# A change to a kernel

A Trainium2 kernel in Tile. Each change is traced through the code before it is run; then its result is given, and at the end why.

## The inputs

From the reference program:

~~~python
kernel_name = 'mk_pixart_seq_d2_seqx_r4_8dd993'
~~~

The reference program's inputs, by name, type and shape:

~~~text
x: float32 [16, 256, 256]
cond_1024: float32 [16, 256]
ctx_768: float32 [16, 256, 192]
L0_xcond_ln1_w: float32 [256]
L0_xcond_ln1_b: float32 [256]
L0_xcond_g1_w: float32 [256, 256]
L0_xcond_g1_b: float32 [256]
L0_xcond_b1_w: float32 [256, 256]
L0_xcond_b1_b: float32 [256]
L0_xcond_ln2_w: float32 [256]
L0_xcond_ln2_b: float32 [256]
L0_xcond_g2_w: float32 [256, 256]
L0_xcond_g2_b: float32 [256]
L0_xcond_b2_w: float32 [256, 256]
L0_xcond_b2_b: float32 [256]
L0_xcond_sa_wq: float32 [256, 1024]
L0_xcond_sa_wkv: float32 [256, 2048]
L0_xcond_sa_wo: float32 [1024, 256]
L0_xcond_sa_bo: float32 [256]
L0_xcond_ca_lnc_w: float32 [192]
L0_xcond_ca_lnc_b: float32 [192]
L0_xcond_ca_wq: float32 [256, 1024]
L0_xcond_ca_wkv: float32 [192, 2048]
L0_xcond_ca_wo: float32 [1024, 256]
L0_xcond_ca_bo: float32 [256]
L0_xcond_ff_w1: float32 [256, 1024]
L0_xcond_ff_b1: float32 [1024]
L0_xcond_ff_w2: float32 [1024, 256]
L0_xcond_ff_b2: float32 [256]
L1_xcond_ln1_w: float32 [256]
L1_xcond_ln1_b: float32 [256]
L1_xcond_ln2_w: float32 [256]
L1_xcond_ln2_b: float32 [256]
L1_xcond_ln3_w: float32 [256]
L1_xcond_ln3_b: float32 [256]
L1_xcond_Wqkv: float32 [256, 768]
L1_xcond_bqkv: float32 [768]
L1_xcond_Wos: float32 [256, 256]
L1_xcond_bos: float32 [256]
L1_xcond_Wq: float32 [256, 256]
L1_xcond_bq: float32 [256]
L1_xcond_Wk: float32 [192, 256]
L1_xcond_bk: float32 [256]
L1_xcond_Wv: float32 [192, 256]
L1_xcond_bv: float32 [256]
L1_xcond_Woc: float32 [256, 256]
L1_xcond_boc: float32 [256]
L1_xcond_W1: float32 [256, 1024]
L1_xcond_b1: float32 [1024]
L1_xcond_W2: float32 [1024, 256]
L1_xcond_b2: float32 [256]
L1_xcond_Wmod: float32 [256, 1536]
L1_xcond_bmod: float32 [1536]
~~~

## The kernel

This version passes the check below. Parts that the changes do not touch are left out, as marked.

~~~python
from contextlib import ExitStack
import numpy as np
import concourse.bass as bass
import concourse.tile as tile
from concourse import mybir
from concourse.masks import make_identity
from concourse._compat import with_exitstack
F32 = mybir.dt.float32
I32 = mybir.dt.int32
AF = mybir.ActivationFunctionType
ALU = mybir.AluOpType
AX = mybir.AxisListType
P = 128
N = 256
D = 256
DC = 192
CW = 96
H = 16
EPS = 1e-5
NT = N // P
# ... lines 21 to 23 left out
S_BANKS = 4
# ... lines 25 to 33 left out
def fast(ctx: ExitStack, tc: tile.TileContext, a: dict, out: bass.AP, flag):
    nc = tc.nc
    NB = a["x"].shape[0]
# ... lines 37 to 40 left out
    work = ctx.enter_context(tc.tile_pool(name="work", bufs=2))
    stat = ctx.enter_context(tc.tile_pool(name="stat", bufs=4))
    psum = ctx.enter_context(tc.tile_pool(name="psum", bufs=1, space=bass.MemoryType.PSUM))
    banks = psum.tile([P, 8, 512], F32, name="banks")
    def bank(i, *inner):
        flat = banks[:, i, :]
        if len(inner) == 1:
            return flat[:, 0 : inner[0]]
        return flat[:, 0 : inner[0] * inner[1]].rearrange("p (a n) -> p a n", n=inner[1])
# ... lines 50 to 53 left out
    def product(out, lhsT, rhs, start, stop, **more):
        for g in range(4):
            cut = slice(32 * g, 32 * g + 32)
# ... lines 57 to 79 left out
        r, _, w = row_of[name]
# ... lines 81 to 97 left out
        for _ in range(n):
# ... lines 99 to 101 left out
    def condition():
# ... lines 103 to 111 left out
        pr = bank(4, n_rows)
# ... lines 113 to 116 left out
    def load_modulation(shift_w, scale_w, name, eng=nc.sync):
        w = wpool.tile([P, KC, 2, D], F32, tag="mod", name=f"mod_{name}", bufs=1)
        for s, src in enumerate((shift_w, scale_w)):
# ... lines 120 to 123 left out
        addend = stat.tile([P, KC, NB], F32, tag="add", name=f"add_{name}", bufs=4)
# ... lines 125 to 133 left out
    def modulation(name, at, w, silu, *vectors):
        pm = bank(at, P)
# ... lines 136 to 142 left out
        nc.scalar.copy(flat, pm)
        transpose_condition(1, silu)
        turned = bank(at - 1, P)
        nc.tensor.transpose(turned, flat, ident)
        return factors(name, turned.rearrange("p (s c b) -> p s c b", s=2, b=32)[:, :, :, 0:NB], *vectors)
    def modulation_turned(name, of, at, w, *vectors):
        pm = bank(at, P)
# ... lines 150 to 156 left out
        nc.scalar.copy(flat, pm)
# ... lines 158 to 166 left out
    def modulation_in_strips(name, of, at, w, *vectors):
        pm = bank(at, P)
# ... lines 169 to 175 left out
        nc.scalar.copy(flat, pm)
        def later(at):
            turned = bank(at, P)
# ... lines 179 to 190 left out
        at = 2 * (i - 1) * D
# ... lines 192 to 204 left out
    def wtile(shape, tag, name, bufs=1):
        return wpool.tile(shape, F32, tag=tag, name=name, bufs=bufs)
    def load_layer0_attention(kind, part, between=None):
        halves = [slice(i * 512, (i + 1) * 512) for i in range(4)]
        wkv_src = chunked(a[f"{kind}_wkv"])
        w = {}
        if part in ("first", "last"):
            i = ("first", "last").index(part)
            wk, wq = (wtile([P, 2, 512], f"w{n}{i}", f"w{n}{i}_{kind}") for n in "kq")
            nc.sync.dma_start(out=wk, in_=wkv_src[:, :, halves[i]])
            nc.sync.dma_start(out=wq, in_=chunked(a[f"{kind}_wq"])[:, :, halves[i]])
            w[f"wk{i}"], w[f"wq{i}"] = wk, wq
            if between is not None and i == 0:
                between()
        if part == "values":
            w["wv"] = wtile([P, 2, H * 64], "wv", f"wv_{kind}")
            for i in range(2):
                nc.sync.dma_start(out=w["wv"][:, :, halves[i]], in_=wkv_src[:, :, halves[2 + i]])
        if part == "early":
# ... lines 224 to 227 left out
    def load_layer1_self(part):
        if part != "early":
            return {}
        w = wtile([P, KC, 3 * D], "wv", "wqkv_b")
# ... lines 232 to 234 left out
        return {"wq": w[:, :, 0:D], "wk": w[:, :, D : 2 * D], "wv": w[:, :, 2 * D :], "wo": wo,
# ... lines 236 to 238 left out
    def load_layer1_cross(part):
        if part != "early":
# ... lines 241 to 244 left out
        wv = wtile([P, 2, D], "wk1", "wv_c")
        nc.sync.dma_start(out=wv, in_=chunked(a["Wv_filled"]))
        wo = wtile([P, KC, D], "wo", "wo_b2", 2)
        nc.sync.dma_start(out=wo, in_=chunked(a["L1_xcond_Woc"]))
        return {"wq": wqk[:, 0], "wk": wqk[:, 1], "wv": wv, "wo": wo,
# ... lines 250 to 252 left out
    def load_ffn(w1n, w2n, b1n, b2n, key, part):
        if part in ("first", "last"):
            i = ("first", "last").index(part)
# ... lines 256 to 258 left out
        if part == "early":
# ... lines 260 to 264 left out
    def zero_values():
        i = len(wide_v)
        wide_v.append(work.tile([P, NT, 8, 64], F32, tag="v", name=f"wide_v{i}"))
# ... lines 268 to 329 left out
    def affine(pt, cw, scale, bias, tag, name, eng=nc.gpsimd, bufs=2):
        dst = work.tile([cw, 2, N], F32, tag=tag, name=name, bufs=bufs)
        nc.scalar.activation(dst[:, 0, :], pt[:, 0, :], AF.Identity, bias=bias(0), scale=scale(0))
        if eng is nc.scalar:
            nc.scalar.activation(dst[:, 1, :], pt[:, 1, :], AF.Identity, bias=bias(1), scale=scale(1))
        else:
            eng.tensor_scalar(dst[:, 1, :], pt[:, 1, :], scale(1), bias(1), ALU.mult, ALU.add)
        return dst
    ctx_tiles = {}
    def load_ctx(job):
        b, key = job["b"], job["key"]
        if job["layer"] == 0:
# ... lines 342 to 344 left out
        else:
            job["kT"] = work.tile([P, 2, N], F32, tag="cT", name=f"cT_{key}")
            nc.sync.dma_start(out=job["kT"], in_=a["ctx_turned"][b].rearrange("(c p) n -> p c n", p=P))
    def prepare_moments(job):
        job["moments"] = moments(xs[job["b"]], job["key"])
    def prepare_norm(job):
        job["turned"] = turn(normalized(xs[job["b"]], job.pop("moments"), D, job["key"]), 4, job["key"])
        add_bias(job)
    def add_bias(job):
        x = xs[job["b"]]
        for t in range(NT):
            nc.gpsimd.tensor_tensor(x[:, t, :], x[:, t, :], job["phase"]["w"]["bo"], ALU.add)
    def context_moments(job):
        if job["cross"] and job["layer"] == 0:
            job["cmoments"] = moments(ctx_tiles[job["key"]], f"c{job['key']}")
    def prepare_context(job):
        if job["cross"] and job["layer"] == 0:
            key = job["key"]
            found = job.pop("cmoments")
            job["cturned"] = turn_context(normalized(ctx_tiles.pop(key), found, DC, f"c{key}"), f"c{key}")
    def prepare_fetch(job):
        job["hraw"] = fetched(job.pop("turned"), 4, job["key"])
        if "cturned" in job:
            job["craw"] = fetched_context(job.pop("cturned"), f"c{job['key']}")
    def prepare_input(job, eng=nc.gpsimd):
        b, key = job["b"], job["key"]
        factor, addend = job["phase"]["mod"]
        tag, bufs = ("qk", 4) if job["kind"] == "ffn" and b % 4 >= 2 else ("hT", 2)
        job["hT"] = hT = affine(
            job.pop("hraw"), P,
            lambda c: factor[:, c, b : b + 1], lambda c: addend[:, c, b : b + 1], tag, f"hT_{key}",
            nc.vector if b == 0 and job["p"] == 0 else eng, bufs,
        )
        if not job["cross"]:
            job["kT"] = hT
        elif job["layer"] == 0:
            job["kT"] = affine(
                job.pop("craw"), P,
                lambda c: column("L0_xcond_ca_lnc_w", c), lambda c: column("L0_xcond_ca_lnc_b", c),
                "cT", f"cT_{key}",
# ... lines 385 to 408 stand in the diff
            if len(wide_v) < 2:
                zero_values()
            job["v"] = wide_v[job["b"] % 2]
        pv = bank(at, NT, D)[:, t, :]
        for k in range(2):
            product(pv, kT[:, k, t * P : (t + 1) * P], w["wv"][:, k, :], k == 0, k == 1)
        nc.vector.tensor_tensor(
            job["v"][:, t].rearrange("p q (r e) -> p q r e", e=16)[:, :, 0:4:3, :],
# ... lines 417 to 431 stand in the diff
        pq = bank(first_bank + half, 2, N)
        for k in range(1 if cross else 2):
            product(
                pq[:, 1, :], w[f"wk{u // 2}"][:, k, at : at + P], job["kT"][:, k, :],
                k == 0 and not cross, k == 1 or cross,
            )
        for k in range(2):
            product(pq[:, 0, :], w[f"wq{u // 2}"][:, k, at : at + P], job["hT"][:, k, :], k == 0, k == 1)
        turns = []
        for s in range(2):
            m = work.tile([P, 2, N], F32, tag=f"m{s}", name=f"m{s}_{key}_{u}_{half}")
            nc.vector.tensor_tensor(m, pq, rope[:, s : s + 1, :].to_broadcast([P, 2, N]), ALU.mult)
            turns.append(m)
        job["turns"].append(turns)
        if half == 1:
            (even_cos, even_sin), (odd_cos, odd_sin) = job["turns"]
            job["turns"] = []
            for out, (x, y) in enumerate(((even_cos, odd_sin), (odd_cos, even_sin))):
                r = work.tile([P, 2, N], F32, tag="qk", name=f"qk_{key}_{u}_{out}", bufs=4)
                nc.gpsimd.tensor_tensor(r, x, y, (ALU.subtract, ALU.add)[out])
                job["qk"].setdefault(u, []).append(r)
    def stage_a(job, c, at):
        w, key = job["phase"]["w"], job["key"]
        cut = slice(c * P, (c + 1) * P)
        pq = bank(at, 2, N)
        for s, (wt, src) in enumerate(((w["wq"], job["hT"]), (w["wk"], job["kT"]))):
            for k in range(2):
                product(pq[:, s, :], wt[:, k, cut], src[:, k, :], k == 0, k == 1)
        q = work.tile([P, N], F32, tag="ctx", name=f"q_{key}_{c}")
        nc.vector.tensor_scalar(q, pq[:, 0, :], w["bq"](c), None, ALU.add)
        k1 = work.tile([P, 2, N], F32, tag=("both", "squares")[c], name=f"k_{key}_{c}", bufs=1)
        nc.vector.scalar_tensor_tensor(
            k1, pq[:, 1:2, :].to_broadcast([P, 2, N]), w["bk"](c),
            mask[:, 0:2].rearrange("p (e o) -> p e o", o=1).to_broadcast([P, 2, N]), ALU.add, ALU.mult,
        )
# ... lines 467 to 502 stand in the diff
            job["squares"].rearrange("p b k -> p (b k)"), job.pop("both").rearrange("p h n -> p (h n)")
        )
    def stage_reduce(job, u):
        if u == 0:
            job["rows"] = work.tile([P, 4, 32], F32, tag="inv", name=f"rows_{job['key']}")
        nc.vector.tensor_reduce(job["rows"][:, u, :], job.pop("squares"), AX.X, ALU.add)
    def sum_up(job, at):
        key = job["key"]
        total = bank(at, 32)
        product(total, job.pop("rows").rearrange("p u b -> p (u b)"), fold, True, True)
# ... lines 513 to 516 left out
        nc.sync.dma_start(out=sums_seen[n].rearrange("u h (b i) -> (u h b) i", i=32), in_=r)
        spread = job["spread"] = work.tile([P, 4, N], F32, tag="spread", name=f"spread_{key}", bufs=1)
        for h in range(4):
            nc.sync.dma_start(
                out=spread[32 * h : 32 * h + 32], in_=sums_seen[n][:, h, :].partition_broadcast(32)
            )
    def scale(job):
        spread = job.pop("spread")
        for u in range(4):
            part = job["raw"][u]
# ... lines 527 to 540 stand in the diff
            job["halves"].append(work.tile([P, 4, N], F32, tag="part", name=f"raw_{key}_{u}", bufs=4))
        raw = job["halves"][-1][:, 2 * (u % 2) : 2 * (u % 2) + 2, :]
# ... lines 543 to 555 stand in the diff
            job["sums"] = work.tile([P, N], F32, tag="inv", name=f"sums_{key}")
        raw, sums = job["parts"][0][:, c, :], job["sums"]
        if e == 0:
            nc.scalar.activation(raw, o, AF.Copy, scale=mask[:, 0:1])
        else:
            nc.vector.scalar_tensor_tensor(raw, o, mask[:, 1:2], raw, ALU.mult, ALU.add)
        eighth = mask[:, 4 - 2 * e + c : 5 - 2 * e + c]
        if c == 0 and e == 0:
            nc.scalar.activation(sums, o, AF.Copy, scale=eighth)
        else:
            nc.vector.scalar_tensor_tensor(sums, o, eighth, sums, ALU.mult, ALU.add)
# ... lines 567 to 572 left out
    def invert(job):
        r = job["inverse"] = job.pop("sums")
        nc.vector.reciprocal(r, r)
    def normalize(job):
        key, r = job["key"], job["inverse"]
        part = job["parts"][0]
        spread = work.tile([P, 4, N], F32, tag="spread", name=f"spread_{key}", bufs=1)
        for c in range(2):
            nc.vector.stream_shuffle(spread[:, c, :], r, [16 + 8 * c] * 16 + [8 * c] * 16)
            nc.gpsimd.tensor_tensor(part[:, c, :], part[:, c, :], spread[:, c, :], ALU.mult)
    def ffn_products(job, u, at):
        w = job["phase"]["w"]
        ph = job["ph"] = bank(at, 2, N)
# ... lines 586 to 591 left out
    def ffn_hidden(job, u):
        w, key = job["phase"]["w"], job["key"]
        if "ph" not in job:
            ffn_products(job, u, next_bank())
        ph = job.pop("ph")
        if job["b"] % 4 < 2 and u == 0:
            whole = work.tile([P, 2, 4, N], F32, tag="v", name=f"g_{key}")
            job["halves"] = [whole[:, 0], whole[:, 1]]
        elif job["b"] % 4 >= 2 and u % 2 == 0:
            job["halves"].append(work.tile([P, 4, N], F32, tag="part", name=f"g_{key}_{u}", bufs=4))
        g = job["halves"][u // 2][:, 2 * (u % 2) : 2 * (u % 2) + 2, :]
        for c in range(2):
            nc.scalar.activation(g[:, c, :], ph[:, c, :], AF.Gelu, bias=column(w["b1"], 2 * u + c))
        job["parts"].append(g)
# ... lines 606 to 615 left out
    def fold_input(pair, eng):
        first, second = pair
        b = [[job["hT"][:, k, :] for job in pair] for k in range(KC)]
        if first["b"] % 4 == 0:
            halves = [work.tile([P, 2, N], F32, tag="cT", name=f"inner{i}_{first['key']}") for i in range(2)]
            t1, t2, t3, t4 = (halves[i // 2][:, i % 2, :] for i in range(4))
# ... lines 622 to 629 left out
    def gelu(job, out, src, c):
        nc.scalar.activation(out, src, AF.Gelu, bias=column(job["phase"]["w"]["b1"], c))
    def block_products(job, out, m, start):
        half = job["b"] % 2
        for c in range(2):
            at = (2 * half + c) * P
            product(
                out[:, c, :], job["phase"]["input_w"][m][:, at : at + P], job["inner"][m], start and c == 0, True,
                skip_group_check=True,
            )
    def pair_hidden(job, pair, part):
        key, half = job["key"], job["b"] % 2
# ... lines 642 to 649 stand in the diff
            nc.scalar.copy(copy, x)
            nc.vector.tensor_tensor(six, y, copy, ALU.add)
            if half == 0:
                for one in pair:
                    if one["b"] % 4 < 2:
                        g = work.tile([P, 2, 4, N], F32, tag="v", name=f"g_{one['key']}")
                        one["halves"] = [g[:, 0], g[:, 1]]
                    else:
                        one["halves"] = [
                            work.tile([P, 4, N], F32, tag="part", name=f"g{i}_{one['key']}", bufs=4) for i in range(2)
# ... lines 660 to 667 stand in the diff
            block_products(job, y, 7, False)
            for c in range(2):
                gelu(job, top[:, c, :], x[:, c, :], 2 * half + c)
            nc.vector.tensor_tensor(seven, y, copy, ALU.add)
            nc.vector.tensor_tensor(bottom2, z, seven, ALU.add)
        else:
            block_products(job, y, 4, False)
            block_products(job, z, 3, False)
            for c in range(2):
                gelu(job, bottom2[:, c, :], bottom2[:, c, :], 4 + 2 * half + c)
            nc.vector.tensor_tensor(bottom, y, copy, ALU.add)
            nc.vector.tensor_tensor(top2, z, six, ALU.add)
            for c in range(2):
                gelu(job, bottom[:, c, :], bottom[:, c, :], 4 + 2 * half + c)
            for c in range(2):
                gelu(job, top2[:, c, :], top2[:, c, :], 2 * half + c)
# ... lines 684 to 692 left out
    def fold_hidden(job, eng, *which):
        a = [[job["halves"][k][:, :, t * P : (t + 1) * P] for k in range(2)] for t in range(2)]
# ... lines 695 to 700 left out
    def output_products(job, *which):
        if "at" not in job:
            job["at"] = [bank(next_bank(), 4, P) for _ in range(2)]
        first, second = job["at"]
        places = {2: first[:, 0], 3: first[:, 1], 4: first[:, 2], 1: first[:, 3],
                  5: second[:, 0], 6: second[:, 1], 7: second[:, 2]}
        for m in which:
            for c in range(4):
                product(places[m], job["folded"][m][:, c, :], job["phase"]["output_w"][m][:, c, :], c == 0, c == 3)
# ... lines 710 to 727 left out
    def finish_last(job):
        first, second, third = (bank(next_bank(), 4, P) for _ in range(3))
        places = {2: first[:, 0], 4: first[:, 1], 7: first[:, 2], 1: first[:, 3],
                  5: second[:, 0], 6: second[:, 1], 3: third[:, 0]}
        for m in (1, 2, 4, 7, 5, 6, 3):
            for c in range(4):
                product(places[m], job["folded"][m][:, c, :], job["phase"]["output_w"][m][:, c, :], c == 0, c == 3)
# ... lines 735 to 756 left out
    def fold_inner(job, eng, *which):
        a = [[job["halves"][k][:, :, t * P : (t + 1) * P] for k in range(2)] for t in range(2)]
        folded = job.setdefault("folded", {3: a[0][0], 4: a[1][1]})
        sums = {5: (a[0][0], a[0][1], ALU.add), 2: (a[1][0], a[1][1], ALU.add), 1: (a[0][0], a[1][1], ALU.add),
                7: (a[0][1], a[1][1], ALU.subtract), 6: (a[1][0], a[0][0], ALU.subtract)}
        for m in which:
            folded[m] = work.tile([P, 4, P], F32, tag="folded", name=f"folded_{job['key']}_{m}", bufs=5)
            eng.tensor_tensor(folded[m], *sums[m])
    def finish_folded(job, at):
        x, weights, hidden = xs[job["b"]], job["phase"]["folded"], job.pop("folded")
        hurry = len(at) == 3
        first, second, third = (bank(i, 4, P) for i in (at if hurry else (*at, at[1])))
        places = {5: first[:, 0], 2: first[:, 1], 4: first[:, 2], 3: first[:, 3],
                  1: third[:, 0], 7: second[:, 1], 6: second[:, 2]}
        for m in (3, 6, 4, 5, 2, 1, 7) if hurry else places:
            for c in range(4):
                product(places[m], hidden[m][:, c, :], weights[m][:, c, :], c == 0, c == 3)
# ... lines 774 to 785 left out
    def finish(job, at, tiles=(0, 1)):
        b, key, w = job["b"], job["key"], job["phase"]["w"]
        wt = w["wo"]
        n = 2 * len(job["parts"])
        py = bank(at, NT, D)
        for t in tiles:
            for c in range(n):
                product(
                    py[:, t, :], job["parts"][c // 2][:, c % 2, t * P : (t + 1) * P], wt[:, c, :],
# ... lines 795 to 800 left out
    def look_outside():
        worst = const.tile([P, 4], F32, name="worst")
        every = wtile([P, 2, 2 * NB * 16 * N // P], "wv", "every")
# ... lines 804 to 813 left out
    def count_outside():
        pw = bank(next_bank(), 4)[0:1]
# ... lines 816 to 819 left out
    phases = [
        {"layer": 0, "kind": "attn", "cross": False, "load": lambda part: load_layer0_attention("sa", part, load_first),
         "mod_load": lambda: layer0_modulation(1)},
        {"layer": 0, "kind": "attn", "cross": True, "load": lambda part: load_layer0_attention("ca", part), "mod_load": None},
        {"layer": 0, "kind": "ffn", "cross": False, "mod_load": lambda: layer0_modulation(2),
         "load": lambda part: load_ffn("L0_xcond_ff_w1", "L0_xcond_ff_w2", "L0_xcond_ff_b1", "L0_xcond_ff_b2", "a", part)},
        {"layer": 1, "kind": "attn", "cross": False, "load": load_layer1_self, "mod_load": lambda: layer1_modulation(1)},
        {"layer": 1, "kind": "attn", "cross": True, "load": load_layer1_cross, "mod_load": lambda: layer1_modulation(2)},
        {"layer": 1, "kind": "ffn", "cross": False, "mod_load": lambda: layer1_modulation(3),
         "load": lambda part: load_ffn("L1_xcond_W1", "L1_xcond_W2", "L1_xcond_b1", "L1_xcond_b2", "b", part)},
# ... lines 830 to 837 left out
    def load_phase(p, part):
        ph = phases[p]
        if part == "early" and ph["layer"] == 0 and p > 0:
            ph["make_mod"] = ph["mod_load"]() if ph["mod_load"] else lambda at: phases[p - 1]["mod"]
        ph.setdefault("w", {}).update(ph["load"](part))
    jobs, steps = [], []
    for p, ph in enumerate(phases):
        for b in range(NB):
            job = {"phase": ph, "p": p, "layer": ph["layer"], "kind": ph["kind"], "cross": ph["cross"], "b": b,
                   "key": f"{p}_{b}", "index": len(jobs), "qk": {}, "pr": {}, "turns": [], "raw": [], "parts": [], "halves": [],
                   "last": p == len(phases) - 1}
            steps += [(len(jobs), s) for s in range(4 if ph["kind"] == "ffn" else 2)]
            jobs.append(job)
    def attention(i, layer):
        if i < len(steps):
            j, s = steps[i]
            if jobs[j]["kind"] == "attn" and jobs[j]["layer"] == layer:
                return jobs[j], s
        return None
    def scores(i):
        at0, at1 = attention(i, 0), attention(i, 1)
        if at0:
            for e in range(2):
                stage_s(at0[0], 2 * at0[1] + e, 4 * e)
        if at1:
            for e in range(2):
# ... lines 864 to 871 stand in the diff
    phases[0]["make_mod"] = phases[0]["mod_load"]()
    load_x(0)
    nc.sync.dma_start(out=rows, in_=a["rows"])
    for part in ("first", "last", "early"):
        load_phase(0, part)
    for b in range(3, NB):
        load_x(b)
    silu = condition()
    jobs[0]["hraw"] = banks[:, 6:8, 0:N]
# ... lines 881 to 890 left out
    for e in range(2):
        for half in range(2):
            rotary((jobs[0], 0), e, half)
# ... lines 894 to 903 left out
    for i, (j, s) in enumerate(steps):
        job = jobs[j]
        ffn, layer0 = job["kind"] == "ffn", job["layer"] == 0
        prev = jobs[j - 1] if j else None
        nxt, after, third = (jobs[j + n] if j + n < len(jobs) else None for n in (1, 2, 3))
        late = prev if not ffn else jobs[j - 2] if prev["kind"] == "ffn" else None
        if late is not None and (late["kind"] == "ffn" or late["layer"] == 1):
            late = None
        make_mod = None
        more = job["p"] + 1 < len(phases)
        if s == 1 and job["b"] == (3 if ffn else 1) and more:
            load_phase(job["p"] + 1, "early")
            if job["layer"] == 1:
                for part in ("first", "last"):
                    load_phase(job["p"] + 1, part)
        leaving = layer0 and not ffn and job["b"] == NB - 1
        if layer0 and not ffn and job["b"] == NB - 2 and s == 1:
# ... lines 921 to 923 left out
        if layer0 and not ffn and s == 1 and job["b"] == 2:
            make_mod = phases[job["p"] + 1]
        if layer0 and not ffn and s == 1 and job["b"] == 3:
# ... lines 927 to 929 left out
        if ffn and layer0 and job["b"] in (2, 5, 8):
# ... lines 931 to 935 left out
        for job_ahead, layer in ((third, 0), (after, 1)):
            if s == 0 and job_ahead is not None and job_ahead["cross"] and job_ahead["layer"] == layer:
                load_ctx(job_ahead)
        if ffn:
            b = job["b"]
            ending = layer0 and b >= NB - 2
# ... lines 942 to 947 left out
            if b == 0 and s == (1 if layer0 else 0):
                prepare_moments(third)
            if b == 2 and s == 0 and layer0:
# ... lines 951 to 955 left out
            if s == 0:
                if b == 0 and layer0:
                    sum_up(prev, next_bank())
                elif b == 0:
                    invert(prev)
                    third["turned"] = turn(
                        normalized(xs[third["b"]], third.pop("moments"), D, third["key"]), 4, third["key"]
# ... lines 963 to 965 left out
                if b == 1 and not layer0:
                    finish(jobs[j - 2], next_bank())
                if after is not None and not (b == 0 and layer0):
# ... lines 969 to 971 left out
            if s == 1:
                if layer0 and b in (3, 6, 9):
# ... lines 974 to 977 left out
                if 2 <= b < NB - 2:
                    prepare_input(after, nc.scalar)
                    if b % 2 == 1 and (b < NB - 4 or not layer0):
# ... lines 981 to 985 left out
            if s == 2:
                if b == 0 and layer0:
                    prepare_norm(third)
                    prepare_fetch(after)
                if b == 1:
                    fold_output_weights(job["phase"], nc.vector)
                    if not layer0:
                        show_sums(jobs[j - 2])
                        for one in jobs[j + 1 : j + 3]:
                            prepare_input(one, nc.scalar)
# ... lines 996 to 998 left out
            if s == 3:
# ... lines 1000 to 1008 left out
                then = attention(i + 1, 1)
                if then:
                    stage_a(then[0], 0, next_bank())
                    for t in range(NT):
                        layer1_values(then[0], next_bank(), t)
                if b == 1 and layer0:
                    for one in jobs[j + 1 : j + 3]:
                        prepare_input(one, nc.scalar)
                elif ending:
                    prepare_input(after)
                if b == 0 and layer0:
                    scale(prev)
                elif b == 1:
                    fold_input(jobs[j + 1 : j + 3], nc.vector)
        elif layer0:
# ... lines 1024 to 1034 stand in the diff
            if late is not None and s == 0:
# ... lines 1036 to 1049 stand in the diff
                if then:
                    finish_folded(late, (4, 5))
                else:
                    finish(late, 7)
            if late is not None and s == 0:
                scale(late)
                if nxt["kind"] == "attn":
                    fold_inner(late, nc.gpsimd, 5, 2, 1)
            if nxt["kind"] == "attn" and s == 0:
                layer0_values(nxt)
# ... lines 1060 to 1063 left out
            else:
# ... lines 1065 to 1067 left out
                if job["b"] == 0:
                    fold_weights(job["phase"])
        else:
            then = attention(i + 1, 1)
# ... lines 1072 to 1074 left out
            if then:
                stage_a(then[0], then[1], at)
# ... lines 1077 to 1090 left out
            else:
                prepare_norm(third)
                prepare_input(after)
                if job["cross"] and job["b"] == 5:
# ... lines 1095 to 1105 left out
def general(ctx: ExitStack, tc: tile.TileContext, a: dict, out: bass.AP):
    nc = tc.nc
    NB = a["x"].shape[0]
# ... lines 1109 to 1112 left out
    work = ctx.enter_context(tc.tile_pool(name="work", bufs=2))
    stat = ctx.enter_context(tc.tile_pool(name="stat", bufs=4))
    psum = ctx.enter_context(tc.tile_pool(name="psum", bufs=3, space=bass.MemoryType.PSUM))
# ... lines 1116 to 1118 left out
    def evacuate(dst, src):
        flip[0] ^= 1
        if flip[0]:
            nc.scalar.copy(dst, src)
# ... lines 1123 to 1151 left out
        for key, src in (
            ("q1", a["L1_xcond_bqkv"][0:D]), ("k1", a["L1_xcond_bqkv"][D : 2 * D]),
            ("q2", a["L1_xcond_bq"]), ("k2", a["L1_xcond_bk"]),
        ):
# ... lines 1156 to 1161 left out
        r, _, w = row_of[name]
# ... lines 1163 to 1173 left out
    for s, src in enumerate((cond, silu)):
# ... lines 1175 to 1177 left out
    pr = ps([P, n_rows], "p_rows")
    nc.tensor.transpose(pr, rows, ident[:n_rows, :n_rows])
    nc.vector.tensor_copy(cols, pr)
# ... lines 1181 to 1185 left out
    def modulation(name, which, w, ln_w, ln_b, shift_b, scale_b):
# ... lines 1187 to 1196 left out
        for m in range(KC):
            one = stat.tile([P, NB], F32, tag="one", name=f"one_{name}_{m}")
            nc.vector.tensor_scalar(one, pm[:, 1, m, :], scale_b(m), 1.0, ALU.add, ALU.add)
            nc.vector.tensor_scalar(factor[:, m, :], one, ln_w(m), None, ALU.mult)
            nc.vector.tensor_scalar(one, one, ln_b(m), None, ALU.mult)
            nc.vector.scalar_tensor_tensor(addend[:, m, :], pm[:, 0, m, :], shift_b(m), one, ALU.add, ALU.add)
# ... lines 1203 to 1211 left out
        at = 2 * (i - 1) * D
# ... lines 1213 to 1222 left out
    def load_x(b):
        t = resid.tile([P, NT, D], F32, tag=f"x{b}", name=f"x{b}")
        nc.sync.dma_start(out=t, in_=a["x"][b].rearrange("(t p) d -> p t d", p=P))
        xs.append(t)
# ... lines 1227 to 1234 left out
    def load_layer0_attention(kind):
        pre = f"L0_xcond_{kind}_"
        kp = P if kind == "sa" else CW
        wq = wtile([P, KC, H * 64], "wq", f"wq_{kind}")
        wkv = wtile([kp, 2, 2 * H * 64], "wkv", f"wkv_{kind}")
        wo = wtile([P, 8, D], "wo", f"wo_{kind}")
        for half in range(2):
            cut = slice(half * 512, (half + 1) * 512)
            nc.sync.dma_start(out=wq[:, :, cut], in_=chunked(a[pre + "wq"])[:, :, cut])
            nc.sync.dma_start(out=wkv[:, :, cut], in_=chunked(a[pre + "wkv"], kp)[:, :, cut])
            cut = slice(1024 + half * 512, 1024 + (half + 1) * 512)
            nc.sync.dma_start(out=wkv[:, :, cut], in_=chunked(a[pre + "wkv"], kp)[:, :, cut])
        nc.sync.dma_start(out=wo, in_=chunked(a[pre + "wo"]))
        return {"wq": wq, "wk": wkv, "wv": wkv[:, :, H * 64 :], "wo": wo,
# ... lines 1249 to 1256 left out
    def load_layer1_self():
        raw = wtile([P, KC, 3 * D], "wkv", "wqkv_b")
        nc.sync.dma_start(out=raw, in_=chunked(a["L1_xcond_Wqkv"]))
        wide = wtile([P, 2, KC, H * 32], "wq", "wide_b1")
# ... lines 1261 to 1264 left out
        return {"wq": wide[:, 0], "wk": wide[:, 1], "wv": raw[:, :, 2 * D :], "wo": wo,
                "bo": broadcast_row(a["L1_xcond_bos"], "bo", "bo_b1"),
                "bv": broadcast_row(a["L1_xcond_bqkv"][2 * D : 3 * D], "bv", "bv_b1"), "bias": ("q1", "k1")}
    def load_layer1_cross():
# ... lines 1269 to 1272 left out
        wide = wtile([P, 2, 2, H * 32], "wq", "wide_b2")
# ... lines 1274 to 1277 left out
        return {"wq": wide[:, 0], "wk": wide[0:CW, 1], "wv": raw[0:CW, 2], "wo": wo,
# ... lines 1279 to 1311 left out
    def affine(pt, cw, scale, bias, tag, name):
        dst = work.tile([cw, 2, N], F32, tag=tag, name=name)
        nc.scalar.activation(dst[:, 0, :], pt[:, 0, :], AF.Identity, bias=bias(0), scale=scale(0))
        nc.vector.tensor_scalar(dst[:, 1, :], pt[:, 1, :], scale(1), bias(1), ALU.mult, ALU.add)
# ... lines 1316 to 1320 left out
        ctx_tiles[job["key"]] = t
    def prepare(job):
        b, key, w = job["b"], job["key"], job["phase"]["w"]
# ... lines 1324 to 1333 left out
        kT, kp = hT, P
        if job["cross"]:
            kp = CW
            src = ctx_tiles.pop(key)
            if job["layer"] == 0:
                pt = transposed(normalized(src, DC, f"c{key}"), CW, f"cT_{key}")
                kT = affine(
# ... lines 1341 to 1343 left out
            else:
                kT = work.tile([CW, 2, N], F32, tag="cT", name=f"cT_{key}")
# ... lines 1346 to 1348 left out
        if job["layer"] == 0:
            for half in range(2):
                v = work.tile([P, NT, 512], F32, tag="v", name=f"v_{key}_{half}", bufs=3)
                for t in range(NT):
                    pv = ps([P, 512], f"p_v_{key}_{half}_{t}")
# ... lines 1354 to 1360 left out
        else:
            v = work.tile([P, NT, D], F32, tag="v", name=f"v_{key}", bufs=3)
            pv = ps([P, NT, D], f"p_v_{key}")
# ... lines 1364 to 1373 left out
        w, key = job["phase"]["w"], job["key"]
# ... lines 1375 to 1383 left out
        key = job["key"]
# ... lines 1385 to 1405 left out
    def stage_s(job, u):
        key = job["key"]
        qk, at, hd = job["qk"].pop(u)
        step = 64 if job["layer"] == 0 else 32
        pr = work.tile([P, 2, NT, N], F32, tag="pr", name=f"pr_{key}_{u}", bufs=3)
        top = stat.tile([P, 2, NT], F32, tag="top", name=f"top_{key}_{u}")
        total = stat.tile([P, 2, NT], F32, tag="total", name=f"total_{key}_{u}")
        for j in range(2):
            r = at + j * step
            sc = psum.tile([P, NT, N], F32, tag="s", name=f"p_s_{key}_{u}_{j}", bufs=S_BANKS)
# ... lines 1416 to 1429 left out
    def stage_t(job, u):
        key = job["key"]
        pr, inv = job["soft"].pop(u)
        prTs = []
        for j in range(2):
            pt = psum.tile([P, 2, N], F32, tag="t", name=f"p_t_{key}_{u}_{j}", bufs=2)
            for c in range(2):
                for t in range(NT):
                    nc.tensor.transpose(
                        pt[:, c, t * P : (t + 1) * P], pr[:, j, t, c * P : (c + 1) * P], ident
                    )
            prT = work.tile([P, 2, N], F32, tag="prT", name=f"prT_{key}_{u}_{j}", bufs=3)
            evacuate(prT, pt)
            prTs.append(prT)
        job["prT"][u] = (prTs, inv)
    def stage_o(job, u):
        key = job["key"]
        hd = 64 if job["layer"] == 0 else 16
        prTs, inv = job["prT"].pop(u)
        per = 512 // hd if job["layer"] == 0 else H
# ... lines 1450 to 1460 left out
        if u % units == 0:
            job["o"].append(work.tile([P, NT, 2 * units * hd], F32, tag="o", name=f"o_{key}_{u}", bufs=3))
# ... lines 1463 to 1468 left out
        b, key = job["b"], job["key"]
        py = ps([P, NT, D], f"p_y_{key}")
# ... lines 1471 to 1477 left out
    def finish_attention(job):
        key = job["key"]
        n = 8 if job["layer"] == 0 else 2
        parts = []
        for i in range(n // 2):
            src = job["o"][i // 2][:, :, (i % 2) * 2 * P : (i % 2 + 1) * 2 * P]
            oT = work.tile([P, 2, N], F32, tag="part", name=f"oT_{key}_{i}", bufs=6)
# ... lines 1485 to 1488 left out
        w, key = job["phase"]["w"], job["key"]
        ph = ps([P, 2, N], f"p_h_{key}_{u}")
        g = work.tile([P, 2, N], F32, tag="part", name=f"g_{key}_{u}", bufs=6)
# ... lines 1492 to 1551 left out
        job = jobs[j]
# ... lines 1553 to 1627 left out
~~~

## The check

Each version is built for the chip and then run in the instruction-level simulator with its race detector on. The run must end, and the outputs must be finite and agree with the reference within bounds. A version can fail by a data race, a semaphore race, a deadlock, NaN or inf, wrong values, a read of memory that it has not written, or a refusal by the build. The simulator fills memory that was never written with NaN and refuses most reads of bytes that still belong to an earlier tile. Tile gives a tile its slot at its first write; tiles of one tag take their slots in the order in which the code first writes them, while other ready work may be reordered; a deadlock over slots is found when the kernel is built.

## Change 1, to the kernel above

~~~diff
--- before.py
+++ after.py
@@ -385,24 +385,32 @@
             )
     def layer0_values(job):
         w, key, kT = job["phase"]["w"], job["key"], job["kT"]
-        job["v"] = work.tile([P, NT, H * 64], F32, tag="v", name=f"v_{key}")
+        v = job["v"] = work.tile([P, NT, H * 64], F32, tag="v", name=f"v_{key}")
         halves = [slice(half * 512, (half + 1) * 512) for half in range(2)]
-        places = [[bank(6 - 2 * t + half, 512) for half in range(2)] for t in range(NT)]
-        for t in range(NT):
+        places = [[bank(4 + 2 * t + half, 512) for half in range(2)] for t in range(NT)]
+        for t in (1, 0):
             for pv, cut in zip(places[t], halves):
                 for k in range(1 if job["cross"] else 2):
                     product(pv, kT[:, k, t * P : (t + 1) * P], w["wv"][:, k, cut], k == 0, k == 1)
-        for t in range(NT if job["cross"] else 0):
-            for g in range(2):
-                for half, (pv, cut) in enumerate(zip(places[t], halves)):
-                    r, m = slice(64 * half, 64 * half + 64), slice(64 * g, 64 * g + 64)
-                    nc.tensor.matmul(
-                        pv[m], kT[r, 1, t * P + 64 * g : t * P + 64 * g + 64], w["wv"][r, 1, cut],
-                        start=False, stop=True,
-                    )
-        for t in range(NT):
-            for pv, cut in zip(places[t], halves):
-                nc.scalar.copy(job["v"][:, t, cut], pv)
+        if not job["cross"]:
+            for t in (1, 0):
+                for pv, cut in zip(places[t], halves):
+                    nc.scalar.copy(v[:, t, cut], pv)
+            return
+        for part in (slice(0, 256), slice(256, 512)):
+            for i in range(2):
+                for g in range(2):
+                    for half, t in ((0, 0), (0, 1), (1, 0), (1, 1)):
+                        r, at = 64 * half + 32 * ((t + i) % 2), t * P + 64 * g
+                        nc.tensor.matmul(
+                            places[t][half][64 * g : 64 * g + 64, part], kT[r : r + 32, 1, at : at + 64],
+                            w["wv"][r : r + 32, 1, half * 512 + part.start : half * 512 + part.stop],
+                            start=False, stop=(i == 1),
+                        )
+        for part in (slice(0, 256), slice(256, 512)):
+            nc.scalar.copy(
+                v.rearrange("p t (half c) -> p (t half) c", c=512)[:, :, part], banks[:, 4:8, part]
+            )
     def layer1_values(job, at, t):
         w, kT = job["phase"]["w"], job["kT"]
         if t == 0:
@@ -417,15 +425,17 @@
             pv.rearrange("p (q r e) -> p q r e", r=2, e=16),
             w["bv"].rearrange("p (q r e) -> p q r e", r=2, e=16), ALU.add,
         )
-    def start_keys(job, u, at):
-        for g in range(2):
-            for half in range(2):
-                col = (2 * (u % 2) + half) * P + 64 * g
-                r, m = slice(64 * half, 64 * half + 64), slice(64 * g, 64 * g + 64)
-                nc.tensor.matmul(
-                    bank(at + half, 2, N)[m, 1, :], job["phase"]["w"][f"wk{u // 2}"][r, 1, col : col + 64],
-                    job["kT"][r, 1, :], start=True, stop=False,
-                )
+    def start_keys(job, s):
+        for i in range(2):
+            for g in range(2):
+                for e, half in ((0, 0), (1, 0), (0, 1), (1, 1)):
+                    col = (2 * e + half) * P + 64 * g
+                    r = 64 * half + 32 * ((e + i) % 2)
+                    nc.tensor.matmul(
+                        bank(2 * e + half, 2, N)[64 * g : 64 * g + 64, 1, :],
+                        job["phase"]["w"][f"wk{s}"][r : r + 32, 1, col : col + 64], job["kT"][r : r + 32, 1, :],
+                        start=(i == 0), stop=False,
+                    )
     def stage_rotary(job, u, half, first_bank):
         w, key, cross = job["phase"]["w"], job["key"], job["cross"]
         at = (2 * (u % 2) + half) * P
@@ -467,36 +477,33 @@
         for e in range(2):
             job["qk"][2 * c + e] = (q, k1[:, e, :])
     def stage_s(job, u, at):
-        key = job["key"]
+        key, layer0 = job["key"], job["layer"] == 0
         pair = job["qk"].pop(u)
         for t in range(NT):
-            for half in range(2 if job["layer"] == 0 else 1):
+            for half in range(2 if layer0 else 1):
                 for g, h in [(g, h) for g in range(2) for h in range(4)]:
                     r = slice(32 * h, 32 * h + 32)
                     keys = slice(t * P + 64 * g, t * P + 64 * g + 64)
-                    if job["layer"] == 0:
+                    if layer0:
                         lhs, rhs = pair[half][r, 1, keys], pair[half][r, 0, :]
                     else:
                         lhs, rhs = pair[1][r, keys], pair[0][r, :]
                     nc.tensor.matmul(
                         banks[64 * g : 64 * g + 64, at + h, t * N : (t + 1) * N], lhs, rhs,
-                        start=(half == 0), stop=(half == 1 or job["layer"] == 1),
+                        start=(half == 0), stop=(half == 1 or not layer0),
                     )
-        prs = []
-        for p in range(2):
-            pr = work.tile([P, 2, NT, N], F32, tag="pr", name=f"pr_{key}_{u}_{p}", bufs=4)
-            sc = banks[:, at + 2 * p : at + 2 * p + 2, :].rearrange("p h (t n) -> p h t n", n=N)
-            parts = 2 if job["layer"] == 1 and u % 2 == 0 and p == 0 else 1
-            for i in range(parts):
-                one = slice(i, i + 1) if parts == 2 else slice(0, 2)
-                nc.scalar.activation(pr[:, one], sc[:, one], AF.Exp, scale=0.125 if job["layer"] == 0 else 0.25)
-            prs.append(pr)
-        job["pr"][u] = prs
-    def stage_t(job, u, p):
-        pr = job["pr"][u][p]
-        if p == 0:
-            job["both"] = work.tile([P, 4, N], F32, tag="both", name=f"both_{job['key']}_{u}", bufs=1)
-        nc.vector.tensor_tensor(job["both"][:, 2 * p : 2 * p + 2, :], pr[:, :, 0, :], pr[:, :, 1, :], ALU.add)
+        pr = job["pr"][u] = work.tile([P, 4, NT, N], F32, tag="pr", name=f"pr_{key}_{u}")
+        sc = banks[:, at : at + 4, :].rearrange("p h (t n) -> p h t n", n=N)
+        if layer0:
+            for t in range(NT):
+                nc.scalar.activation(pr[:, :, t, :], sc[:, :, t, :], AF.Exp, scale=0.125)
+        else:
+            for one in [slice(0, 1), slice(1, 2), slice(2, 4)] if u % 2 == 0 else [slice(0, 2), slice(2, 4)]:
+                nc.scalar.activation(pr[:, one], sc[:, one], AF.Exp, scale=0.25)
+    def stage_t(job, u):
+        pr = job["pr"][u]
+        job["both"] = work.tile([P, 4, N], F32, tag="both", name=f"both_{job['key']}_{u}", bufs=1)
+        nc.vector.tensor_tensor(job["both"], pr[:, :, 0, :], pr[:, :, 1, :], ALU.add)
     def stage_turn(job, u):
         job["squares"] = work.tile([P, 32, 32], F32, tag="squares", name=f"squares_{job['key']}_{u}", bufs=1)
         nc.vector.transpose(
@@ -527,14 +534,14 @@
             nc.gpsimd.tensor_tensor(part, part, spread[:, u : u + 1, :].to_broadcast([P, 2, N]), ALU.mult)
             job["parts"].append(part)
     def layer0_sums(job, u, at):
-        key, v, prs = job["key"], job["v"], job["pr"].pop(u)
+        key, v, pr = job["key"], job["v"], job["pr"].pop(u)
         o = bank(at, 2, N)
         for half in range(2):
             for t in range(NT):
                 for h in range(4):
                     col = (4 * u + h) * 64 + 32 * half
                     nc.tensor.matmul(
-                        o[32 * h : 32 * h + 32, half, :], v[:, t, col : col + 32], prs[h // 2][:, h % 2, t, :],
+                        o[32 * h : 32 * h + 32, half, :], v[:, t, col : col + 32], pr[:, h, t, :],
                         start=(t == 0), stop=(t == NT - 1),
                     )
         if u % 2 == 0:
@@ -543,13 +550,13 @@
         nc.scalar.copy(raw, o)
         job["raw"].append(raw)
     def layer1_sums(job, c, e, at):
-        key, v, prs = job["key"], job["v"], job["pr"].pop(2 * c + e)
+        key, v, pr = job["key"], job["v"], job["pr"].pop(2 * c + e)
         o = bank(at, N)
         for t in range(NT):
             for h in range(4):
                 nc.tensor.matmul(
                     o[32 * h : 32 * h + 32], v[:, t, 4 * c + h, 32 * e : 32 * e + 32],
-                    prs[h // 2][:, h % 2, t, :], start=(t == 0), stop=(t == NT - 1),
+                    pr[:, h, t, :], start=(t == 0), stop=(t == NT - 1),
                 )
         if c == 0 and e == 0:
             job["parts"].append(work.tile([P, 4, N], F32, tag="part", name=f"oT_{key}", bufs=4)[:, 0:2, :])
@@ -642,8 +649,8 @@
         mine = slice(2 * half, 2 * half + 2)
         if part == 0:
             job["places"] = x, y, z = [bank(next_bank(), 2, N) for _ in range(3)]
-            job["sums"] = [work.tile([P, 2, 2, N], F32, tag="pr", name=f"sums{i}_{key}", bufs=4) for i in range(2)]
-            copy, six = (job["sums"][0][:, i] for i in range(2))
+            job["sums"] = work.tile([P, 4, 2, N], F32, tag="pr", name=f"sums_{key}")
+            copy, six = (job["sums"][:, 2 * i : 2 * i + 2, 0, :] for i in range(2))
             block_products(job, x, 1, True)
             block_products(job, y, 6, True)
             block_products(job, z, 5, True)
@@ -660,8 +667,8 @@
                         ]
             return
         x, y, z = job["places"]
-        copy, six = (job["sums"][0][:, i] for i in range(2))
-        seven = job["sums"][1][:, 0]
+        copy, six = (job["sums"][:, 2 * i : 2 * i + 2, 0, :] for i in range(2))
+        seven = job["sums"][:, 0:2, 1, :]
         (top, bottom), (top2, bottom2) = ([h[:, mine, :] for h in one["halves"]] for one in pair)
         if part == 1:
             block_products(job, x, 2, False)
@@ -864,8 +871,7 @@
                 stage_s(at1[0], 2 * at1[1] + e, 4 * ((e + at1[1]) % 2))
         then = attention(i + 1, 0)
         if then and then[0]["cross"]:
-            for e in range(2):
-                start_keys(then[0], 2 * then[1] + e, 2 * e)
+            start_keys(*then)
     def rotary(then, e, half):
         if then:
             stage_rotary(then[0], 2 * then[1] + e, half, 2 * e)
@@ -1024,11 +1030,9 @@
             then = attention(i + 1, 0)
             if leaving and s == 1 and nxt["kind"] == "ffn":
                 fold_input_weights(nxt["phase"], nc.gpsimd)
-            stage_t(job, 2 * s, 0)
-            stage_t(job, 2 * s, 1)
+            stage_t(job, 2 * s)
             stage_turn(job, 2 * s)
             rotary(then, 0, 0)
-            stage_t(job, 2 * s + 1, 0)
             rotary(then, 0, 1)
             if late is not None and s == 1 and then:
                 fold_inner(late, nc.gpsimd, 7, 6)
@@ -1036,14 +1040,14 @@
                 sum_up(late, 6)
             if make_mod:
                 make_mod["mod"] = make_mod["make_mod"](6)
-            stage_t(job, 2 * s + 1, 1)
+            stage_t(job, 2 * s + 1)
+            stage_reduce(job, 2 * s)
             rotary(then, 1, 0)
             rotary(then, 1, 1)
             if leaving and s == 0:
                 load_phase(job["p"] + 1, "last")
             for e in range(2):
                 layer0_sums(job, 2 * s + e, 4 + e if then else e)
-            stage_reduce(job, 2 * s)
             stage_turn(job, 2 * s + 1)
             stage_reduce(job, 2 * s + 1)
             if late is not None and s == 1:
~~~

### Trace

1. The hunks in order.
- `layer0_values`: `places` moves from bank `6 - 2t + half` to `4 + 2t + half`, with t issued 1 then 0. The cross tail becomes 32-row matmuls in two column parts. Two wide copies read `banks[:, 4:8, part]`.
- `start_keys`: one call per step, 32-row tiles, banks 0 to 3, `start=(i == 0)`.
- `stage_s`, `stage_t`: tag `pr` goes from two `[P, 2, NT, N]` tiles with `bufs=4` to one `[P, 4, NT, N]` tile with the pool's 2. `both` is written by one add.
- `layer0_sums`, `layer1_sums`: index `pr[:, h, t, :]`.
- `pair_hidden`: `sums` becomes one `pr` tile, with new views for `copy`, `six`, `seven`.
- `scores`: calls `start_keys(*then)`.
- Main loop: `stage_t` calls merged, `stage_reduce(job, 2 * s)` moved up.

2. Values, first part. Old banks: t=0 in 6, 7 and t=1 in 4, 5. New banks: t=0 in 4, 5 and t=1 in 6, 7, with t=1 issued first. TensorE therefore still meets the banks as 6, 7, 4, 5, and the self-attention copies follow that order. `v[:, t, cut]` receives `places[t][half]`, the matching product.

3. Values, cross tail: is the contraction the same? The old matmul for (t, half, g) contracted rows `64 * half` to `64 * half + 64`. Now `r = 64 * half + 32 * ((t + i) % 2)`.
- i=0: (half 0, t 0) r=0, bank 4; (0, 1) r=32, bank 6; (1, 0) r=64, bank 5; (1, 1) r=96, bank 7.
- i=1: r=32, bank 4; r=0, bank 6; r=96, bank 5; r=64, bank 7.

Each bank gets both 32-row strips of its half. Weight columns are `half * 512 + part`, output columns `part`, key columns `t * P + 64 * g`, as before. `kT` and `wv` start at the same partition r, one of 0, 32, 64, 96. All have `start=False` and add onto the k=0 product, whose `start=True` write covered all 512 columns. `stop=True` on part 0 before part 1 accumulates is harmless on the chip: the Trainium skill, "PSUM — Partial Sum Buffer", states that `last_mm` has no observable effect. The sum is unchanged.

4. Do two row tiles write one bank at once? That same page warns that TensorE writes from different row tiles into one bank and quadrant collide. Take bank 4, partitions 0 to 63, columns 0 to 255. Matmul 1 (i=0, g=0) writes it from row tile 0, and matmul 9 (i=1, g=0) adds to it from row tile 32. Between them stand row tiles 32, 64, 96, then 0, 32, 64, 96 for g=1. The Trainium skill, "TensorE: Matmul & The Clock Gate", states that matmuls start and end in program order and that tiles on different row groups run concurrently. Matmul 5 uses row group 0 again with new weights. A weight load overlaps a running matmul only on another row group or through the background buffer, so matmul 5 streams after matmul 1. Matmul 9 starts after matmul 5. Matmul 9 also shares row group 32 with matmuls 2 and 6. On the array the two writes to that quadrant are thus apart.

The closer pair is matmul 5 (bank 4, partitions 64 to 127, row tile 0) and matmul 9 (bank 4, partitions 0 to 63, row tile 32), four issues apart. These lie in different quadrants. Bank 6 gives matmul 6 (row 32) and matmul 10 (row 0), likewise in different quadrants. Within each group of four, the four row tiles hit four banks. No semaphore separates these matmuls. The order rests on row-group reuse, and how strictly the detector judges that distance is open.

5. The wide copies. `"p t (half c) -> p (t half) c"` gives index `2t + half`, and `banks[:, 4:8]` index j is bank `4 + j = 4 + 2t + half`. Both shapes are `[P, 4, 256]`. Could the copy of part 0 read a bank while TensorE writes part 1? Both copies are traced after all matmuls, and Tile serializes same-bank pairs of two engines within a tensor. ScalarE may read PSUM, and 1024 elements is below its limit. All of `v` gets written.

6. `start_keys`. The old code had u = 2s + e, `at = 2e`, column `(2 * (u % 2) + half) * P + 64 * g`, weight `wk{u // 2}`. With u % 2 = e and u // 2 = s the new lines give the same bank, column and weight. `attention` returns `jobs[j], s`, which fits `(job, s)`.
- i=0: bank 0 r=0, bank 2 r=32, bank 1 r=64, bank 3 r=96.
- i=1: bank 0 r=32, bank 2 r=0, bank 1 r=96, bank 3 r=64.

`start=True` at (i=0, g=0) clears bits on partitions 0 to 63 only, and at g=1 on 64 to 127 only. Neither clears the other's partial sum, so i=1 adds. `stage_rotary` then adds k=0 with `k == 0 and not cross` false, before the `wq` group starts in that bank. The row-tile spacing equals that of step 4.

7. Tag `pr`, space and slots. Before: 4 slots of 2·2·256·4 = 4096 bytes. After: 2 slots of 8192 bytes. Both total 16384. `scores(i)` writes two tiles, filling both slots as four tiles did. Readers are `stage_t` and the `layer*_sums` of step i. The placement of `scores` and the layer 1 loop are left out. The printed diff removes no `stage_t` call there, and `both` serves layer 0. The number of live units is two before and after. In `pair_hidden` a job held two of four slots and now holds one of two. The old second tile was first written at part 1, the new whole tile at part 0. The caller's order across a pair is left out, but two jobs fit at once. No cycle appears.

8. The exps. Layer 0: `pr[:, :, t, :]` from `sc[:, :, t, :]`, four banks, t = 0 and 1, covering the tile. Layer 1, even u: heads 0, 1, then 2 to 3; odd u: 0 to 1, 2 to 3. This is the old split. `prs[h // 2][:, h % 2, t, :]` is `pr[:, h, t, :]`, and `both[:, h]` is the sum over t as before.

9. `sums` views. `copy` is `[:, 0:2, 0, :]`, `six` is `[:, 2:4, 0, :]`, `seven` is `[:, 0:2, 1, :]`, each `[P, 2, N]`. In units of 256 elements `copy` holds rows 0, 2, `seven` rows 1, 3, `six` rows 4, 6. They are disjoint. `copy` and `six` are written at part 0, `seven` is written at part 1 before `bottom2` reads it. Rows 5 and 7 stay unwritten and unread.

10. VectorE order with the one-slot tags. The sequence is `stage_t(2s)`, `stage_turn(2s)`, rotary multiplies, `stage_t(2s + 1)`, `stage_reduce(2s)`, rotary multiplies again, `stage_turn(2s + 1)`, `stage_reduce(2s + 1)`. The first `both` is read by `stage_turn(2s)` before the second is written. The first `squares` is reduced before the second is written. At u=0 `rows` takes an `inv` slot earlier than before. `sum_up(late, 6)`, which pops the older `rows`, still stands above it, and no `inv` tile is written between the new place and the old one, so the order of writes within that tag is kept.

11. Weighing. Contractions, the set of banks, accumulate flags, views and slot bytes all agree with the old version, and no certain fault was found. The riskiest new access is the i=1 accumulation from another row tile into a bank that i=0 wrote. It is closed by the order `for i`, `for g`, four banks, with `32 * ((t + i) % 2)`, which puts a reuse of each row group between the two writes. A bank conflict report there remains the main possible failure, with a slot deadlock on `pr` in the lines left out second. The forecast is a pass.

Verdict before the run: it passes the check (chance of passing: 70 in 100).

### Result

The version failed with a data race.

~~~text
PsumBankConflict: PSUM bank conflict (core 0): PE WRITE(banks_77) and the earlier PE WRITE(banks_77) both use PSUM bank 4, partitions 0-31, and nothing orders them: the earlier instruction is PE instruction #7205 and engine PE is only synchronized with PE instructions through #7188. PSUM collision: two Tensor Engine matmuls from different row tiles (stationary operands at SBUF partitions 0 and 32, tiling mode 32x64) write the same PSUM bank quadrant (partitions 0-63 and 0-63) without ordering. The PE array runs different row tiles of one tiling mode concurrently; on trn2 this is NRT error 1004 (PSUM_COLLISION) at 4 or more fp32 columns per matmul and silently wrong sums at 1-2 columns.
Prior Instruction I-9846 :  PE Matmult wait:S[Pool_49]>=333 out=[dt.float32@banks_77_set+2048:[[4096, 64], [1, 256]]] in=[dt.float32@wv_ca_9306_set+1024:[[2048, 32], [1, 256]], dt.float32@cT_1_0_9590_set+256:[[512, 32], [1, 64]]] start_tensor_calc=False stop_tensor_calc=False tile_size=(32, 64) tile_position=(0, 0) 
Current Instruction I-9854 :  PE Matmult out=[dt.float32@banks_77_set+2048:[[4096, 64], [1, 256]]] in=[dt.float32@wv_ca_9306_set+66560:[[2048, 32], [1, 256]], dt.float32@cT_1_0_9590_set+16640:[[512, 32], [1, 64]]] start_tensor_calc=False stop_tensor_calc=True tile_size=(32, 64) tile_position=(32, 0) 
~~~

## Trying a fix

Both named matmuls write bank 4, partitions 0 to 63, columns 0 to 255. I-9846 (PE #7205) has row tile 0; I-9854 has row tile 32, eight matmuls later. They are `i=0` and `i=1` at `g=0, half=0, t=0`, because `r = 64 * half + 32 * ((t + i) % 2)` changes the row tile under a fixed output. PE is synchronized with itself only through #7188, before the pair. Step 4 took row-group reuse as the missing order, but Tile gives two TensorE writes only queue order. Each bank therefore needs one row tile throughout. A 64-row tile starting at `64 * half` contracts both strips in one matmul and needs no extra bank; splitting the strips over banks would need a further addition. `start_keys` makes the same slip in banks 0 to 3.

~~~diff
--- before.py
+++ after.py
@@ -399,13 +399,12 @@
             return
         for part in (slice(0, 256), slice(256, 512)):
-            for i in range(2):
-                for g in range(2):
-                    for half, t in ((0, 0), (0, 1), (1, 0), (1, 1)):
-                        r, at = 64 * half + 32 * ((t + i) % 2), t * P + 64 * g
-                        nc.tensor.matmul(
-                            places[t][half][64 * g : 64 * g + 64, part], kT[r : r + 32, 1, at : at + 64],
-                            w["wv"][r : r + 32, 1, half * 512 + part.start : half * 512 + part.stop],
-                            start=False, stop=(i == 1),
-                        )
+            for g in range(2):
+                for half, t in ((0, 0), (0, 1), (1, 0), (1, 1)):
+                    r, at = 64 * half, t * P + 64 * g
+                    nc.tensor.matmul(
+                        places[t][half][64 * g : 64 * g + 64, part], kT[r : r + 64, 1, at : at + 64],
+                        w["wv"][r : r + 64, 1, half * 512 + part.start : half * 512 + part.stop],
+                        start=False, stop=True,
+                    )
         for part in (slice(0, 256), slice(256, 512)):
             nc.scalar.copy(
@@ -427,14 +426,13 @@
         )
     def start_keys(job, s):
-        for i in range(2):
-            for g in range(2):
-                for e, half in ((0, 0), (1, 0), (0, 1), (1, 1)):
-                    col = (2 * e + half) * P + 64 * g
-                    r = 64 * half + 32 * ((e + i) % 2)
-                    nc.tensor.matmul(
-                        bank(2 * e + half, 2, N)[64 * g : 64 * g + 64, 1, :],
-                        job["phase"]["w"][f"wk{s}"][r : r + 32, 1, col : col + 64], job["kT"][r : r + 32, 1, :],
-                        start=(i == 0), stop=False,
-                    )
+        for g in range(2):
+            for e, half in ((0, 0), (1, 0), (0, 1), (1, 1)):
+                col = (2 * e + half) * P + 64 * g
+                r = 64 * half
+                nc.tensor.matmul(
+                    bank(2 * e + half, 2, N)[64 * g : 64 * g + 64, 1, :],
+                    job["phase"]["w"][f"wk{s}"][r : r + 64, 1, col : col + 64], job["kT"][r : r + 64, 1, :],
+                    start=True, stop=False,
+                )
     def stage_rotary(job, u, half, first_bank):
         w, key, cross = job["phase"]["w"], job["key"], job["cross"]
~~~

In these two loops every bank now meets one 64-row tile, 0 for `half` 0 and 64 for `half` 1, as in the passing kernel. The sums still cover rows 0 to 63 and 64 to 127, and no slot or byte is added. The column parts, wide copies, single `pr` tile and merged adds stay. The build already accepted their slots; what remains is a later fault in those accesses that the first report hid. A pass is likely. Chance of passing: 86 in 100.

The patched version stopped with an error in the simulator.

~~~text
RuntimeError: I-9854: start=False matmul into banks_77 outside an open accumulation group in that PSUM bank (none started, already stopped, or the data belongs to another group): missing start=True?
~~~

### A second try, on top of the first

The first try's cause held: the bank conflict is gone, and this is another fault that it hid. Counted from I-9846, the first tail matmul of that call, I-9854 is the ninth. The patched loop issues eight per part, so it is `part` 256 to 512 at `g=0, half=0, t=0`, in bank 4, partitions 0 to 63. The first matmul already wrote `stop=True` there for columns 0 to 255. That ends the group which the k=0 product opened over all 512 columns, and the ninth, with `start=False`, finds none open. Change 1 brought this with its column parts and `stop=(i == 1)`, and the first patch kept it. Step 3 weighed that early stop for the chip only. The stop belongs on the second part alone; `start=True` would discard the k=0 sum. `start_keys` never stops early.

~~~diff
--- before.py
+++ after.py
@@ -405,5 +405,5 @@
                         places[t][half][64 * g : 64 * g + 64, part], kT[r : r + 64, 1, at : at + 64],
                         w["wv"][r : r + 64, 1, half * 512 + part.start : half * 512 + part.stop],
-                        start=False, stop=True,
+                        start=False, stop=(part.stop == 512),
                     )
         for part in (slice(0, 256), slice(256, 512)):
~~~

For each bank and `g`, columns 0 to 255 now leave the group open and columns 256 to 511 close it, so neither part meets a closed group. Both wide copies are traced after every matmul and Tile orders them by bank, so they should read closed groups. The main risk is a stop counted by column, which the message speaks against. A later fault in the wide copies or the `pr` accesses may still be hidden; a pass is likely. Chance of passing: 87 in 100.

The patched version passed the check.

The pass confirms that one 64-row tile per bank, with the stop on the last part, satisfies the check; the patched version was not run on a chip. The 64-row tiles of the first try cure the bank conflict. The second try changes only the stop flag, which has no observable effect on the chip, so that part satisfies the simulator's rule and leaves the chip's sums as they were. The first try's "Each bank therefore needs one row tile throughout" is too strict: a real wait between the two row tiles would also do. The patched version gives up the 32-row tiles in both loops and keeps the column parts, wide copies and single `pr` tile. The `start_keys` hunk was never run alone, so its need is not proven. "Counted from I-9846" assumes that the failing version's numbering carries over.

## Why change 1 failed

The Trainium skill, "PSUM — Partial Sum Buffer", gives the rule: TensorE writes from different row tiles of one tiling mode into one bank and quadrant need synchronization by software. Queue order does not count. Before the change, `slice(64 * half, 64 * half + 64)` gave each bank a single 64-row tile in the tail.

That page records error 1004 on trn2 for such writes at 4 fp32 columns or more, and these have 256, so a chip is exposed wherever the two overlap. Whether they overlap at this spacing was not tried on a chip.

The second fault has its own rule: in the simulator a `start=False` matmul without `skip_group_check=True` needs an accumulation group still open in its PSUM bank and partitions, and the stop of such a matmul on some columns closes it there for the others. Before the change each bank and `g` had one tail matmul over all 512 columns, so its stop was the last write. On the chip the stop flag has no observable effect.

The trace in hindsight. Step 4 picked the reported pair, matmuls 1 and 9, and then dismissed it: "On the array the two writes to that quadrant are thus apart." It assumed that reuse of a row group acts as a barrier.

The claim "matmul 5 streams after matmul 1" was unchecked. Matmul 5 has g=1 and writes partitions 64 to 127, so it sits on another column tile, and the TensorE page reports row and column tiles running together. The background weight buffer, named in that same step, was not ruled out. The warning cited at the head of the step demands synchronization, so the step should have ended in a fault.

Step 6 counts the spacing rightly, "The row-tile spacing equals that of step 4", but took over that step's dismissal with it, and step 11 named the loop order as closing the risk. Step 11 also says that the accumulate flags agree with the old version. They do not: the old tail had its stop on the last write to each bank and `g`, and the new one has a stop on part 0 as well.

Step 3 saw `stop=True` on part 0 before part 1 and asked only what the chip does with it. The check also follows whether a group is open, and the run after the first try stopped there. The sums in step 3 and the counts in steps 5, 7 and 9 hold.

To carry over. When a change splits a contraction into row tiles, list the operand start partitions of every matmul that writes each PSUM bank and quadrant. Two different row tiles of one tiling mode on the same bank and quadrant need a real wait or an explicit drain between them, and distance in the TensorE queue supplies neither. When a change splits the output columns of one accumulation group, put the stop on the group's last matmul into that bank and those partitions.
